# Causal attention followed by shared and top-2 routed experts

A Trainium2 kernel in raw Bass, and a series of changes to it. Each change is traced through the code, then its result is given.

The kernel normalises and projects 4096 rows in eight chunks, runs two-pass attention over two batches, and then runs a shared expert and 71 blocks of routed expert rows. Each engine has its own instruction stream, and explicit semaphores are what order the streams against each other. In attention the engines other than GpSimd walk one common `plan`: A items give score maxima, B items give the scores for the exponentials, PV items sum the values, and TR and OT items handle the maxima and the denominators. One SBUF buffer, `arena`, is carved first for the projections, again for attention over the same words, and finally filled with expert weights. Since regions are reused, a semaphore must show that the last reader of the old contents is done before the new writer starts.

## The inputs

The reference program's inputs, by name, type and shape:

~~~text
L0_attn_x: float32 [2, 2048, 512]
L0_attn_CQ_w: float32 [128, 512]
L0_attn_CQ_b: float32 [128]
L0_attn_CQC_w: float32 [0, 128]
L0_attn_CQC_b: float32 [0]
L0_attn_CQR_w: float32 [128, 512]
L0_attn_CQR_b: float32 [128]
L0_attn_CKV_w: float32 [128, 512]
L0_attn_CKV_b: float32 [128]
L0_attn_CKR_w: float32 [128, 512]
L0_attn_CKR_b: float32 [128]
L0_attn_CKC_w: float32 [0, 128]
L0_attn_CKC_b: float32 [0]
L0_attn_CV_w: float32 [128, 128]
L0_attn_CV_b: float32 [128]
L0_attn_OUT_w: float32 [512, 128]
L0_attn_OUT_b: float32 [512]
L0_ffn_gate_w: float32 [8, 512]
L0_ffn_w1: float32 [8, 512, 352]
L0_ffn_w2: float32 [8, 352, 512]
L0_ffn_w3: float32 [8, 512, 352]
L0_ffn_sw1: float32 [512, 352]
L0_ffn_sw2: float32 [352, 512]
L0_ffn_sw3: float32 [512, 352]
~~~

## The kernel

This version passes the check below. Parts that the changes do not touch are left out, as marked.

~~~python
import numpy as np
import concourse.bass as bass
from concourse import mybir
from contextlib import ExitStack
B, S, D = 2, 2048, 512
T = B * S
C = 128
NH, HD = 8, 16
E, H = 8, 352
TOP_K, ROUTED_SCALE = 2, 2.5
P = 128
DC = D // P
NT = T // P
TB = S // P
CH = 512
NCH = T // CH
CT = CH // P
QC = S // CH
HC = -(-H // P)
HP = HC * P
HL = H - (HC - 1) * P
G = 4
NG = NH // G
VW = 32
NB = TOP_K * T // P + E - 1
TERMS = [(0, 0), (0, 1), (1, 0), (1, 1), (0, 2), (2, 0)]
KR = len(TERMS) * HD
KM = KR + 3
N_RC = 4
EPS = 1e-5
NEG = -1e30
fp32, bf16, fp16, i32 = mybir.dt.float32, mybir.dt.bfloat16, mybir.dt.float16, mybir.dt.int32
ALU = mybir.AluOpType
ACT = mybir.ActivationFunctionType
AX = mybir.AxisListType
CONST = {}
_at = 0
for _n, _w in (("ident", P), ("iota_p", P), ("iota_b", NB), ("rev8", NT * E), ("iota_be", NB * E),
# ... lines 39 to 41 left out
CONST_W = _at
CB = {n: (i * P, (i + 1) * P) for i, n in enumerate(("ident", "mask", "mask_t", "before", "ones"))}
def constants():
# ... lines 45 to 49 left out
    put("rev8", np.tile(E - np.arange(E), NT)[None])
    put("iota_be", np.repeat(np.arange(NB), E)[None])
    put("token", np.tile(np.arange(NT) * P, TOP_K)[None] + np.arange(P)[:, None] - T)
# ... lines 53 to 69 left out
    return c, cb, rope
def run_steps(eng, count, body, u=2):
    for k in range(u):
        body(k, k)
    with eng.Fori(1, count // u - 1) as m:
        for q in range(u):
            body(m * u + q, 2 * u + q)
    for k in range(u * (count // u - 1), count):
        body(k, k)
def attention_plan():
# ... lines 80 to 105 left out
    def emit(w, item, side):
        plan.append(item)
        done[side] += w
        while due and due[0][0] <= done["a"] + done["b"]:
            plan.append(due.pop(0)[1])
    def later(distance, item):
        due.append((done["a"] + done["b"] + distance, item))
        due.sort(key=lambda x: x[0])
# ... lines 114 to 117 left out
            n = a_items[at][1][1]
            at += 1
            if at == len(a_items) or a_items[at][1][1] != n:
                plan.append(("NP", n, *chunks[n]))
                later(to_rows, ("TR", n, *chunks[n]))
        emit(w, item, "b")
        if item[0] == "OC":
            later(to_out, ("OT", *item[1:]))
    plan += [x[1] for x in due]
    spread, left = [], []
    for x, item in enumerate(plan):
        if item[0] in ("TR", "OT"):
            spread += left
            left = []
        spread.append(item)
        if item[0] == "OT":
            left = [("RC", item[1], q) for q in range(N_RC)]
        elif left and item[0] == "A":
            spread.append(left.pop(0))
        if not any(y[0] == "A" for y in plan[x:]):
            spread += left
            left = []
    return chunks, spread + left
def program(nc, io):
    ctx = ExitStack()
    with ctx:
        sb = lambda name, shape, dt=fp32: ctx.enter_context(nc.sbuf_tensor(name, shape, dt))
        sem = lambda name: ctx.enter_context(nc.semaphore(name))
        dram = lambda name, shape, dt=fp32: nc.dram_tensor(name, shape, dt, kind="Internal").ap()
        qk_parts = dram("qk_parts", [2, 3, C, T], bf16)
        v_rows = dram("v_rows", [T, NH * VW])
        attn_cols = dram("attn_cols", [C, T])
# ... lines 150 to 165 left out
        cursor = [0]
        def carve(words, dt=fp32):
            a = arena[:, cursor[0]:cursor[0] + words]
            cursor[0] += words
            assert cursor[0] <= sh_at
            return a if dt is fp32 else a.bitcast(dt)
# ... lines 172 to 175 left out
        rot = [carve(CH) for _ in range(2)]
        rest, rest_k = carve(CH), carve(CH)
        parts = [carve(2 * 3 * CH // 2, bf16).rearrange("p (a b n) -> p a b n", a=2, b=3) for _ in range(2)]
        v_out = [carve(CT * NH * VW).rearrange("p (t h w) -> p t h w", t=CT, h=NH) for _ in range(2)]
        w_in = carve(3 * D).rearrange("p (a n) -> p a n", a=3)
        w_t = carve(3 * D).rearrange("p (a c n) -> p a c n", a=3, c=DC)
        cv_w, cv_t = carve(C), carve(C)
        out_w = carve(DC * C).rearrange("p (c n) -> p c n", c=DC)
        gate_w = carve(D)
        constb_in = xn_t[1].rearrange("p c n -> p (c n)")[:, 0:5 * P]
        stack = lambda: carve(G * S // 2, bf16).rearrange("p (j n) -> p j n", j=G)
        beside = cursor[0]
        stack_q, stack_k = [stack()], [stack()]
        m_raw = carve(2 * 2 * G * CT).rearrange("p (a u i j) -> p a u i j", a=2, u=2, j=G)
        m_neg, m_rest = (carve(G * CT).rearrange("p (i j) -> p i j", j=G) for _ in range(2))
        m_parts = [carve(3 * G * CT // 2, bf16) for _ in range(2)]
        m_rows = [carve(CH // 2, bf16) for _ in range(2)]
        cursor[0] = 0
        for _ in range(1, NG):
            stack_q.append(stack())
            stack_k.append(stack())
        v_sb = [carve(TB * G * VW).rearrange("p (t j w) -> p t j w", t=TB, j=G) for _ in range(NG)]
        PS = 2 * G
        probs = carve(PS * CH).rearrange("p (s n) -> p s n", s=PS)
        o_sb = [carve(CH) for _ in range(2)]
        n_sb = [carve(CH) for _ in range(2)]
        inv_den = carve(CH)
        assert cursor[0] <= beside
        b_proj = sb("b_proj", [P, 3])
        b_v = sb("b_v", [P, C])
        stats = sb("stats", [P, CT, 6])
        mv = sb("mv", [P, CT, 2])
        rstd, var, newton = (sb(n, [P, CT]) for n in ("rstd", "var", "newton"))
        N_NORM = 14
        attn_cur = sb("attn_cur", [P, 2, P])
        xg = sb("xg", [P, 2, D])
        xg_t = sb("xg_t", [P, 2, DC, P])
# ... lines 213 to 225 left out
        GR = 4
# ... lines 227 to 236 left out
        psum = ctx.enter_context(nc.psum_tensor("psum", [P, 8, 512], fp32))
# ... lines 238 to 241 left out
        N_PW = 11
# ... lines 243 to 261 left out
        N_STACK = 2 * len(TERMS)
# ... lines 263 to 273 left out
        s_w, s_sw = sem("expert_weights_loaded"), sem("shared_weights_loaded")
        s_zero = sem("act_pad_zeroed")
        def pipe(tag):
            names = ("xg_ready", "xt", "xte", "up", "silu", "a", "at", "ate", "dn", "ye", "rows_0", "rows_1",
                     "stored_0", "stored_1")
            return {x: sem(f"{tag}_{x}") for x in names}
        sh, ro = pipe("shared"), pipe("routed")
        s_xr = [sem(f"x_row_loaded_{i}") for i in range(4)]
        s_ac = [sem(f"attention_tile_loaded_{i}") for i in range(2)]
        s_op, s_x1 = sem("out_projected"), sem("x1_ready")
        s_fl = sem("front_chain")
        s_xns = [sem(f"xn2_stored_{i}") for i in range(2)]
        s_lg, s_sig = sem("logits_ready"), sem("sigmoid_ready")
        s_r = sem("route_chain")
        s_sel, s_cnt = sem("selected_ready"), sem("counts_ready")
        s_oh, s_ohp = sem("one_hot_ready"), sem("one_hot_used")
        s_idx = sem("indices_ready")
        s_cur, s_curs = sem("gather_indices_copied"), sem("scatter_indices_copied")
        chunks, plan = attention_plan()
        NS = len(chunks)
        n_a, n_b, n_pv = (sum(x[0] == w for x in plan) for w in ("A", "B", "PV"))
        misc = [x[:2] for x in plan if x[0] in ("TR", "OT")]
        N_MISC = len(misc)
# ... lines 297 to 302 left out
        def wait_apart(eng, s, value):
            value = value if isinstance(value, int) else eng.to_reg(value)
            eng.wait_ge(s_c, 32)
            eng.wait_ge(s, value)
        block = ctx.enter_context(nc.Block())
        @block.sync
        def _(sp):
            sp.dma_start(const[:, :], io["const"]).then_inc(s_c, 16)
            sp.dma_start(constb_in, io["constb"]).then_inc(s_c, 16)
            for a, n in enumerate(("wq", "wk", "wc")):
                sp.dma_start(w_in[:, a, :], io[n]).then_inc(s_pw, 16)
            sp.dma_start(cv_w, io["wv"]).then_inc(s_pw, 16)
            sp.dma_start(out_w, io["wo"].rearrange("(c p) n -> p c n", p=P)).then_inc(s_pw, 16)
            sp.dma_start(gate_w[0:E, :], io["gate"]).then_inc(s_pw, 16)
            for a, n in enumerate(("bq", "bk", "bc")):
                sp.dma_start(b_proj[:, a:a + 1], io[n].rearrange("(p a) -> p a", a=1)).then_inc(s_pw, 16)
            sp.dma_start(b_v[:, :], io["bv"].rearrange("(a n) -> a n", a=1).broadcast_to([P, C])).then_inc(s_pw, 16)
            sp.dma_start(out_b[:, :], io["bo"].rearrange("(a n) -> a n", a=1).broadcast_to([P, D])).then_inc(s_pw, 16)
            def load_x(n, k):
                if k >= 2:
                    sp.wait_ge(s_xt, n - 1)
                sp.dma_start(x_in[k % 2], x_chunk[bass.ds(n, 1)].rearrange("a p t d -> p (a t) d")).then_inc(s_x[k % 2], 16)
            def load_stacks(b, g):
                for which, stack in enumerate((stack_q[g], stack_k[g])):
                    for r, term in enumerate(TERMS):
                        src = qk_parts[which, term[which], g * G * HD:(g + 1) * G * HD, b * S:(b + 1) * S]
                        sp.dma_start(stack[r * HD:(r + 1) * HD, :, :],
                                     src.rearrange("(j d) n -> d j n", j=G)).then_inc(s_stack[g], 16)
            def load_values(b):
                for g in range(NG):
                    sp.dma_start(v_sb[g].rearrange("p t j w -> p t (j w)"),
                                 v_tiles[:, b * TB:(b + 1) * TB, g * G * VW:(g + 1) * G * VW]).then_inc(s_vld, 16)
            def projections(n, k):
                if k < NCH - 2:
                    load_x(n + 2, k + 2)
                if k == NCH - 2:
                    for i in range(2):
                        sp.wait_ge(s_pst[i], 16 * 3 * (NCH - 2) // 2)
                    load_stacks(0, 0)
                sp.wait_ge(s_vout, n + 1)
                sp.dma_start(v_tiles[:, bass.ds(n * CT, CT)],
                             v_out[k % 2].rearrange("p t h w -> p t (h w)")).then_inc(s_pst[k % 2], 16)
                sp.wait_ge(s_parts, n + 1)
                sp.wait_ge(s_parts_k, n + 1)
                for a in range(2):
                    sp.dma_start(qk_parts[a][:, :, bass.ds(n * CH, CH)].rearrange("b p n -> p b n"),
                                 parts[k % 2][:, a]).then_inc(s_pst[k % 2], 16)
            load_x(0, 0)
            sp.dma_start(rope, io["rope"]).then_inc(s_rld, 16)
            load_x(1, 1)
            sp.dma_start(sh13[:, :, 0:H], io["sw1"].rearrange("(c p) n -> p c n", p=P)).then_inc(s_sw, 16)
            sp.dma_start(sh13[:, :, H + E:], io["sw3"].rearrange("(c p) n -> p c n", p=P)).then_inc(s_sw, 16)
            sp.dma_start(sh2[:, 0:HC - 1, :], io["sw2"][0:(HC - 1) * P].rearrange("(c p) n -> p c n", p=P)).then_inc(s_sw, 16)
            sp.dma_start(sh2[0:HL, HC - 1, :], io["sw2"][(HC - 1) * P:]).then_inc(s_sw, 16)
            run_steps(sp, NCH, projections)
            for i in range(2):
                sp.wait_ge(s_pst[i], 16 * 3 * NCH // 2)
            for k in range(3):
                sp.dma_start(x1[:, k, :], rows(io["x"], k)).then_inc(s_xr[k], 16)
            for b in range(B):
                load_stacks(b, 1)
                load_values(b)
                for item in plan:
                    if item[0] == "TR":
                        _, n, g, c = item
                        sp.wait_ge(s_me, b * N_MISC + misc.index(("TR", n)) + 1)
                        sp.dma_start(stack_q[g][KR:KM, :, c * CH:(c + 1) * CH],
                                     m_rows[n % 2][0:3 * G, :]).then_inc(s_mld[n % 2], 16)
                    if item[0] == "OT":
                        _, n, g, c = item
                        sp.wait_ge(s_att, b * NS + n + 1)
                        for j in range(G):
                            h = (g * G + j) * HD
                            sp.dma_start(attn_cols[h:h + HD, b * S + c * CH:b * S + (c + 1) * CH],
                                         n_sb[n % 2][j * VW:j * VW + HD, :]).then_inc(s_ast[n % 2], 16)
                        if b < B - 1 and n == QC - 1:
                            load_stacks(b + 1, 0)
                sp.wait_ge(s_pv, (b + 1) * n_pv)
            for i in range(2):
                sp.wait_ge(s_ast[i], 16 * G * B * NS // 2)
            def load_attn(n, k):
                if k >= 2:
                    sp.wait_ge(s_op, n - 1)
                sp.dma_start(attn_cur[:, k % 2, :], attn_cols[:, bass.ds(n * P, P)]).then_inc(s_ac[k % 2], 16)
            def load_row(n, k):
                if k >= 4:
                    sp.wait_ge(sh["ye"], n - 3)
                sp.dma_start(x1[:, k % 4, :], rows(io["x"], n)).then_inc(s_xr[k % 4], 16)
            def store_xn2(n, k):
                sp.wait_ge(sh["xg_ready"], n + 1)
                sp.dma_start(rows(xn2_rows, n), xg[:, k % 2, :]).then_inc(s_xns[k % 2], 16)
            def store_y(ss, dst, n, k):
                sp.wait_ge(ss["ye"], n + 1)
                sp.dma_start(rows(dst, n), y_sb[:, k % 2, :]).then_inc(ss[f"stored_{k % 2}"], 16)
            def load_expert(n, part):
                u13 = arena[:, bass.ds(n * (W13 * E // NT), W13)].rearrange("p (c n) -> p c n", c=DC)
                u2 = arena[:, bass.ds(n * (W2 * E // NT) + E * W13, W2)].rearrange("p (c n) -> p c n", c=HC)
                d, h = D * E // NT, H * E // NT
                room, rows_of = (
                    (u13[:, :, 0:H], w1_rows[bass.ds(n * d, D), :].rearrange("(c p) n -> p c n", p=P)),
                    (u13[:, :, H:], w3_rows[bass.ds(n * d, D), :].rearrange("(c p) n -> p c n", p=P)),
                    (u2[:, 0:HC - 1, :], w2_rows[bass.ds(n * h, (HC - 1) * P), :].rearrange("(c p) n -> p c n", p=P)),
                    (u2[0:HL, HC - 1, :], w2_rows[bass.ds(n * h + (HC - 1) * P, HL), :]))[part]
                sp.dma_start(room, rows_of).then_inc(s_w, 16)
            def shared(n, k):
                if k < NT - 3:
                    load_attn(n + 3, k + 3)
                if k < NT - 2:
                    store_xn2(n + 2, k + 2)
                if k >= 1:
                    store_y(sh, io["out"], n - 1, k - 1)
                if k < NT - 3:
                    load_row(n + 3, k + 3)
                load_expert(n - k % 4, k % 4)
            load_attn(0, 0)
            load_attn(1, 1)
            load_attn(2, 2)
            store_xn2(0, 0)
            store_xn2(1, 1)
            run_steps(sp, NT, shared, 4)
            store_y(sh, io["out"], NT - 1, NT - 1)
        @block.gpsimd
        def _(pool):
            def split_k(n, k):
                if k >= 2:
                    wait_apart(pool, s_pst[k % 2], 3 * used(n, k))
                if k >= 1:
                    wait_apart(pool, s_parts_k, n)
                wait_apart(pool, s_gel, 2 * n + 2)
                pt = parts[k % 2]
                nc.gpsimd.tensor_copy(pt[:, 1, 0, :], gel[1]).then_inc(s_split_k, 1)
                pool.wait_ge(s_split_k, 3 * n + 1)
                nc.gpsimd.tensor_tensor(rest_k, gel[1], pt[:, 1, 0, :], ALU.subtract).then_inc(s_split_k, 1)
                wait_apart(pool, s_split_k, 3 * n + 2)
                nc.gpsimd.tensor_copy(pt[:, 1, 1, :], rest_k).then_inc(s_split_k, 1)
                pool.wait_ge(s_split_k, 3 * n + 3)
                nc.gpsimd.tensor_tensor(pt[:, 1, 2, :], rest_k, pt[:, 1, 1, :], ALU.subtract).then_inc(s_parts_k, 1)
            nc.gpsimd.memset(act_sb[:, :, H:], 0.0).then_inc(s_zero, 1)
            for i in range(2):
                nc.gpsimd.memset(v_out[i][:, :, :, HD + 1:], 0.0).then_inc(s_vpad, 1)
                nc.gpsimd.memset(v_out[i][:, :, :, HD:HD + 1], 1.0).then_inc(s_vpad, 1)
            nc.gpsimd.memset(y_sb[:, 0, :], 0.0).then_inc(s_zero_y, 1)
            pool.wait_ge(s_zero_y, 1)
            for rows_of in (xn2_rows, io["out"]):
                pool.dma_start(rows_of[T:T + P, :], y_sb[:, 0, :]).then_inc(s_spare, 16)
            nc.gpsimd.memset(stack_k[0][KR:KM], 1.0).then_inc(s_kone, 1)
            pool.wait_ge(s_kone, 1)
            run_steps(pool, NCH, split_k)
            for i in range(2):
                pool.wait_ge(s_pst[i], 16 * 3 * NCH // 2)
            for g in range(1, NG):
                nc.gpsimd.memset(stack_k[g][KR:KM], 1.0).then_inc(s_kone, 1)
            pool.wait_ge(s_idx, 1)
            pool.wait_ge(s_spare, 32)
            for i in range(2):
                pool.wait_ge(s_xns[i], 16 * NT // 2)
            def gather(n, k):
                if k >= 2:
                    pool.wait_ge(ro["xt"], n - 1)
                nc.gpsimd.tensor_copy(cur_i[:, k % 2:k % 2 + 1], idx_i[:, bass.ds(n, 1)]).then_inc(s_cur, 1)
                wait_apart(pool, s_cur, n + 1)
                nc.gpsimd.indirect_dma_start(
                    out=xg[:, k % 2, :], out_offset=None, in_=xn2_rows[:, :],
                    in_offset=bass.IndirectOffsetOnAxis(ap=cur_i[:, k % 2:k % 2 + 1], axis=0),
                ).then_inc(ro[f"rows_{k % 2}"], 16)
            def scatter(n, k):
                pool.wait_ge(ro["ye"], n + 1)
                if k >= 1:
                    pool.wait_ge(ro[f"stored_{(k - 1) % 2}"], used(n - 1, k - 1) + 16)
                nc.gpsimd.tensor_copy(cur_s[:, k % 2:k % 2 + 1], idx_i[:, bass.ds(n, 1)]).then_inc(s_curs, 1)
                wait_apart(pool, s_curs, n + 1)
                nc.gpsimd.indirect_dma_start(
                    out=io["out"][:, :], out_offset=bass.IndirectOffsetOnAxis(ap=cur_s[:, k % 2:k % 2 + 1], axis=0),
                    in_=y_sb[:, k % 2, :], in_offset=None, compute_op=ALU.add,
                ).then_inc(ro[f"stored_{k % 2}"], 16)
            def routed(n, k):
                if k < NB - 2:
                    gather(n + 2, k + 2)
                if k >= 2:
                    scatter(n - 2, k - 2)
            gather(0, 0)
            gather(1, 1)
            for i in range(2):
                pool.wait_ge(sh[f"stored_{i}"], 16 * NT // 2)
            run_steps(pool, NB, routed)
            scatter(NB - 2, NB - 2)
            scatter(NB - 1, NB - 1)
            for i in range(2):
                pool.wait_ge(ro[f"stored_{i}"], 16 * ((NB + 1 - i) // 2))
        @block.scalar
        def _(act):
            act.wait_ge(s_pw, 16 * N_PW)
            for a in range(3):
                act.wait_ge(s_wt, a + 1)
# ... lines 497 to 502 left out
            def xt_copy(n, k):
                act.wait_ge(s_xt, n + 1)
                if k >= 2:
                    act.wait_ge(s_pk, n - 1)
                for c in range(DC):
                    i = nc.scalar.copy(xn_t[k % 2][:, c, :], psum[:, c, :])
                i.then_inc(s_xte, 1)
            def projections(n, k):
                act.wait_ge(s_pc, n + 1)
# ... lines 512 to 546 left out
                def xt_copy(n, k):
                    act.wait_ge(ss["xt"], n + 1)
                    if k >= 2:
                        act.wait_ge(ss["up"], n - 1)
                    nc.scalar.copy(xg_t[:, k % 2], psum[:, 0, :].rearrange("p (c n) -> p c n", c=DC)).then_inc(ss["xte"], 1)
                def at_copy(n, k):
                    act.wait_ge(ss["at"], n + 1)
                    if k >= 2:
                        act.wait_ge(ss["dn"], n - 1)
                    nc.scalar.copy(act_t[:, k % 2], psum[:, 5, 0:HP].rearrange("p (c n) -> p c n", c=HC)).then_inc(ss["ate"], 1)
                def step(n, k):
                    if k < count - 1:
                        xt_copy(n + 1, k + 1)
                    if k >= 1:
                        at_copy(n - 1, k - 1)
                    act.wait_ge(ss["up"], n + 1)
                    if k >= 1:
                        act.wait_ge(ss["a"], n)
                    nc.scalar.activation(silu[:, :], psum[:, 1 + k % 2, 0:H], ACT.Silu).then_inc(ss["silu"], 1)
# ... lines 566 to 573 left out
        def _(pe):
            pe.wait_ge(s_c, 32)
            pe.wait_ge(s_pw, 16 * N_PW)
            for a in range(3):
                for c in range(DC):
# ... lines 579 to 587 left out
            def transposes(n, k):
                pe.wait_ge(s_xn, n + 1)
                if k >= 1:
                    pe.wait_ge(s_xte, n)
                for c in range(DC):
                    for t in range(CT):
                        i = nc.tensor.transpose(psum[:, c, t * P:(t + 1) * P], x_in[k % 2][:, t, c * P:(c + 1) * P], ident)
                i.then_inc(s_xt, 1)
            def projections(n, k):
                pe.wait_ge(s_xte, n + 1)
                for which, bank, done in ((2, 6, s_pc), (0, 4, s_pq), (1, 5, s_pk)):
                    if k >= 1 and which == 2:
                        pe.wait_ge(s_gc, n)
                    elif k >= 1:
                        pe.wait_ge(s_rope, 2 * n - 1 + which)
                    for c in range(DC):
                        i = nc.tensor.matmul(psum[:, bank, :], w_t[:, which, c, :], xn_t[k % 2][:, c, :],
# ... lines 605 to 608 left out
                pe.wait_ge(s_gc, n + 1)
                if k >= 1:
                    pe.wait_ge(s_vout, n)
                for t in range(CT):
                    i = nc.tensor.matmul(psum[:, 7, t * P:(t + 1) * P], gel[2][:, t * P:(t + 1) * P], cv_t, start=True, stop=True)
                i.then_inc(s_vp, 1)
            pe.wait_ge(s_wte, 6)
            transposes(0, 0)
            run_steps(pe, NCH, projections)
            pe.wait_ge(s_cb, 1)
            pe.wait_ge(s_xte, NCH)
            with pe.Fori(0, B) as b:
                at_a = at_b = at_pv = at_m = 0
                for item in plan:
                    if item[0] == "A":
                        _, n, g, c, i, j, u = item
                        if i == j == u == 0:
                            pe.wait_ge(s_stack[g], (b + 1) * (16 * N_STACK))
                        qt = c * CT + i
                        if at_a >= 2:
# ... lines 629 to 631 left out
                        for k0 in range(2 * CH * u, end, CH):
                            w = min(CH, end - k0)
                            diagonal = k0 + w == (qt + 1) * P
                            ins = nc.tensor.matmul(psum[:, bank, 0:w], stack_q[g][0:KR, j, qt * P:(qt + 1) * P],
                                                   stack_k[g][0:KR, j, k0:k0 + w], start=True, stop=not diagonal)
                            if diagonal:
                                ins = nc.tensor.matmul(psum[:, bank, w - P:w], identb, cbf("mask"), start=False, stop=True)
                            bank += 1
                        ins.then_inc(s_a, 1)
                        at_a += 1
                    if item[0] == "B":
                        _, n, g, c, kt, j = item
                        if at_b == 0:
                            pe.wait_ge(s_kone, NG)
                        if kt == j == 0:
                            pe.wait_ge(s_mld[n % 2], b * (16 * NS // 2) + 16 * (n // 2 + 1))
                        d = max(kt - c * CT, 0)
                        if at_b >= 2:
                            pe.wait_ge(s_e, b * n_b + at_b - 1)
                        bank = 4 + at_b % 2
                        diagonal = kt >= c * CT
                        ins = nc.tensor.matmul(psum[:, bank, 0:CH - d * P], stack_k[g][0:KM, j, kt * P:(kt + 1) * P],
                                               stack_q[g][0:KM, j, c * CH + d * P:(c + 1) * CH], start=True, stop=not diagonal)
                        if diagonal:
                            ins = nc.tensor.matmul(psum[:, bank, 0:P], identb, cbf("mask_t"), start=False, stop=True)
                        ins.then_inc(s_b, 1)
                        at_b += 1
                    if item[0] == "PV":
# ... lines 660 to 662 left out
                        if kt == 0 and n >= 1:
                            pe.wait_ge(s_oe, b * NS + n)
                        if at_pv == 0:
                            pe.wait_ge(s_vld, (b + 1) * (16 * NG))
                        pe.wait_ge(s_e, b * n_b + (at_pv + 1) * G)
                        for j in range(G):
                            ins = nc.tensor.matmul(psum[VW * j:VW * (j + 1), 6, d * P:], v_sb[g][:, kt, j, :],
                                                   probs[:, (at_pv * G + j) % PS, d * P:], start=kt == 0, stop=kt == last)
                        ins.then_inc(s_pv, 1)
                        at_pv += 1
                    if item[0] in ("TR", "OT"):
                        n = item[1]
                        if at_m == 0:
                            pe.wait_ge(s_vout, NCH)
                            pe.wait_ge(s_rope, 2 * NCH)
                        if at_m >= 1:
                            pe.wait_ge(s_me, b * N_MISC + at_m)
                        at_m += 1
                    if item[0] == "TR":
                        pe.wait_ge(s_np, b * NS + n + 1)
                        for i in range(CT):
                            ins = nc.tensor.transpose(m_bank[:, i * P:(i + 1) * P], m_parts[n % 2][:, i * 3 * G:(i + 1) * 3 * G], identb)
                        ins.then_inc(s_m, 1)
                    if item[0] == "OT":
                        pe.wait_ge(s_oe, b * NS + n + 1)
                        nc.tensor.matmul(psum[:, 7, :], cf("den"), o_sb[n % 2], start=True, stop=True).then_inc(s_m, 1)
                pe.wait_ge(s_ar, (b + 1) * n_a)
                pe.wait_ge(s_e, (b + 1) * n_b)
                pe.wait_ge(s_oe, (b + 1) * NS)
                pe.wait_ge(s_me, (b + 1) * N_MISC)
            def experts(ss, count, shared, u):
                def front(n, k):
                    pe.wait_ge(s_ac[k % 2], used(n, k) + 16)
                    if k >= 1:
                        pe.wait_ge(s_x1, n)
                    nc.tensor.matmul(psum[:, 7, :], attn_cur[:, k % 2, :], out_wt[:, :], start=True, stop=True).then_inc(s_op, 1)
                def xt(n, k):
                    if shared:
                        pe.wait_ge(ss["xg_ready"], n + 1)
                    else:
                        pe.wait_ge(ss[f"rows_{k % 2}"], used(n, k) + 16)
                    if k >= 1:
                        pe.wait_ge(ss["xte"], n)
                    for c in range(DC):
                        i = nc.tensor.transpose(psum[:, 0, c * P:(c + 1) * P], xg[:, k % 2, c * P:(c + 1) * P], ident)
                    i.then_inc(ss["xt"], 1)
                def at(n, k):
                    pe.wait_ge(ss["a"], n + 1)
                    if k >= 1:
                        pe.wait_ge(ss["ate"], n)
                    for c in range(HC):
                        i = nc.tensor.transpose(psum[:, 5, c * P:(c + 1) * P], act_sb[:, k % 2, c * P:(c + 1) * P], ident)
                    i.then_inc(ss["at"], 1)
# ... lines 716 to 730 left out
                def down(n, k, e):
                    pe.wait_ge(ss["ate"], n + 1)
                    if k >= 1:
                        pe.wait_ge(ss["ye"], n)
                    for c in range(HC):
                        r = P if c < HC - 1 else HL
                        rhs = sh2[0:r, c, :] if shared else w2[0:r, bass.ds(e, 1), c, :].rearrange("p a n -> p (a n)")
                        i = nc.tensor.matmul(psum[:, 6, :], act_t[0:r, k % 2, c, :], rhs, start=c == 0, stop=c == HC - 1)
                    i.then_inc(ss["dn"], 1)
                def expert(n):
                    return None if shared else pe.value_load(eid_i[0:1, bass.ds(n, 1)], min_val=0, max_val=E - 1)
                def step(n, k):
                    if shared and k < count - 2:
                        front(n + 2, k + 2)
                    if k < count - 1:
                        xt(n + 1, k + 1)
                    if k >= 1:
                        at(n - 1, k - 1)
                    up(n, k, expert(n))
                    if k >= 1:
                        down(n - 1, k - 1, expert(n - 1))
# ... lines 752 to 763 left out
            def one_hot(n, k):
                pe.wait_ge(s_oh, n + 1)
                for r in range(GR):
                    i = nc.tensor.matmul(psum[:, 0, 0:2 * NB], oh_row[:, k % 2, r, :], oh_blk[:, k % 2, r].rearrange("p a n -> p (a n)"),
                                         start=k == 0 and r == 0, stop=k == TOP_K * NT // GR - 1 and r == GR - 1)
                i.then_inc(s_ohp, 1)
# ... lines 770 to 774 left out
        def _(dve):
            def link(ins, s, value):
                ins.then_inc(s, 1)
                dve.wait_ge(s, value)
            def norm_stats(tiles, s, at):
                for t, x in enumerate(tiles):
                    i = nc.vector.bn_stats(stats[:, t, :], x)
                i.then_inc(s, 1)
                wait_apart(dve, s, at + 1)
                for t in range(len(tiles)):
                    i = nc.vector.bn_aggr(mv[:, t, :], stats[:, t, :])
                link(i, s, at + 2)
                m = len(tiles)
                v, y, t = var[:, 0:m], rstd[:, 0:m], newton[:, 0:m]
                link(nc.vector.tensor_scalar(v, mv[:, 0:m, 1], EPS, None, ALU.add), s, at + 3)
                link(nc.vector.tensor_scalar(t.bitcast(i32), v.bitcast(i32), 1, None, ALU.arith_shift_right), s, at + 4)
                link(nc.vector.tensor_scalar(y.bitcast(i32), t.bitcast(i32), -1.0, float(0x5f3759df), ALU.mult, ALU.add), s, at + 5)
                for i in range(3):
                    link(nc.vector.scalar_tensor_tensor(t, y, -0.5, y, ALU.mult, ALU.mult), s, at + 6 + 3 * i)
                    link(nc.vector.tensor_tensor(t, t, v, ALU.mult), s, at + 7 + 3 * i)
                    link(nc.vector.scalar_tensor_tensor(y, t, 1.5, y, ALU.add, ALU.mult), s, at + 8 + 3 * i)
            def norm(n, k):
                dve.wait_ge(s_x[k % 2], used(n, k) + 16)
                if k >= 1:
                    dve.wait_ge(s_xn, n)
                norm_stats([x_in[k % 2][:, t, :] for t in range(CT)], s_ln, N_NORM * n)
                for t in range(CT):
                    i = nc.vector.tensor_scalar(x_in[k % 2][:, t, :], x_in[k % 2][:, t, :], mv[:, t, 0:1], rstd[:, t:t + 1],
                                                ALU.subtract, ALU.mult)
                i.then_inc(s_xn, 1)
            def projections(n, k):
# ... lines 806 to 809 left out
                for a, (bank, done) in enumerate(((4, s_pq), (5, s_pk))):
# ... lines 811 to 820 left out
                    link(nc.vector.scalar_tensor_tensor(rest[half:C, :], psum[0:half, bank, :], b_proj[0:half, a:a + 1],
                                                        rope[0:half, 1, at], ALU.add, ALU.mult), s_half, 2 * n + a + 1)
                    nc.vector.tensor_tensor(rot[a], rot[a], rest, ALU.add).then_inc(s_rope, 1)
                dve.wait_ge(s_vp, n + 1)
                if k >= 2:
                    dve.wait_ge(s_pst[k % 2], 3 * used(n, k))
                for t in range(CT):
                    i = nc.vector.tensor_tensor(v_out[k % 2][:, t, :, 0:HD],
                                                psum[:, 7, t * P:(t + 1) * P].rearrange("p (h w) -> p h w", h=NH),
                                                b_v[:, :].rearrange("p (h w) -> p h w", h=NH), ALU.add)
                i.then_inc(s_vout, 1)
                dve.wait_ge(s_gel, 2 * n + 1)
                dve.wait_ge(s_rope, 2 * n + 2)
                pt = parts[k % 2]
                link(nc.vector.tensor_copy(pt[:, 0, 0, :], gel[0]), s_split, 3 * n + 1)
# ... lines 836 to 838 left out
            dve.wait_ge(s_c, 32)
            nc.vector.tensor_copy(constb[:, :], constb_in).then_inc(s_cb, 1)
            dve.wait_ge(s_pw, 16 * N_PW)
            dve.wait_ge(s_vpad, 4)
            norm(0, 0)
            dve.wait_ge(s_rld, 16)
            run_steps(dve, NCH, projections)
            with dve.Fori(0, B) as b:
                at_a = at_m = links = 0
                n_links = 4 * NS
                for item in plan:
                    if item[0] == "A":
# ... lines 851 to 854 left out
                        src = psum[:, bank:bank + 2, :].rearrange("p a n -> p (a n)")[:, 0:w]
                        nc.vector.tensor_reduce(m_raw[:, n % 2, u, i, j:j + 1], src, AX.X, ALU.max).then_inc(s_ar, 1)
                        at_a += 1
                    if item[0] == "NP":
# ... lines 859 to 864 left out
                            link(nc.vector.tensor_tensor(m_neg, raw[0], raw[1], ALU.max), s_npc, at + 1)
                        else:
                            link(nc.vector.tensor_copy(m_neg, raw[0]), s_npc, at + 1)
                        link(nc.vector.tensor_scalar(mp[:, 0], m_neg, -1.0, None, ALU.mult), s_npc, at + 2)
                        link(nc.vector.scalar_tensor_tensor(m_rest, m_neg, -1.0, mp[:, 0], ALU.mult, ALU.subtract), s_npc, at + 3)
                        link(nc.vector.tensor_copy(mp[:, 1], m_rest), s_npc, at + 4)
                        nc.vector.tensor_tensor(mp[:, 2], m_rest, mp[:, 1], ALU.subtract).then_inc(s_np, 1)
                        links += 4
                    if item[0] in ("TR", "OT"):
                        at_m += 1
                    if item[0] == "TR":
                        n = item[1]
                        dve.wait_ge(s_m, b * N_MISC + at_m)
                        if n >= 2:
                            dve.wait_ge(s_mld[n % 2], b * (16 * NS // 2) + 16 * (n // 2))
                        nc.vector.tensor_copy(m_rows[n % 2][0:3 * G, :], m_bank).then_inc(s_me, 1)
                    if item[0] == "RC":
                        _, n, q = item
                        if q == 0:
                            dve.wait_ge(s_m, b * N_MISC + at_m)
                            if n >= 1:
                                dve.wait_ge(s_att, b * NS + n)
                        part = slice(q * CH // N_RC, (q + 1) * CH // N_RC)
                        ins = nc.vector.reciprocal(inv_den[:, part], psum[:, 7, part])
                        if q == N_RC - 1:
                            link(ins, s_me, b * N_MISC + at_m)
                            if n >= 2:
                                dve.wait_ge(s_ast[n % 2], b * (16 * G * NS // 2) + 16 * G * (n // 2))
                            nc.vector.tensor_tensor(n_sb[n % 2], o_sb[n % 2], inv_den, ALU.mult).then_inc(s_att, 1)
                dve.wait_ge(s_att, (b + 1) * NS)
                for i in range(2):
                    dve.wait_ge(s_mld[i], (b + 1) * (16 * NS // 2))
                    dve.wait_ge(s_ast[i], (b + 1) * (16 * G * NS // 2))
            dve.wait_ge(s_zero, 1)
            dve.wait_ge(s_spare, 32)
            def experts(ss, count, shared, u):
                def front(n, k):
                    row = x1[:, k % 4, :]
                    dve.wait_ge(s_op, n + 1)
                    dve.wait_ge(s_xr[k % 4], used4(n, k) + 16)
                    link(nc.vector.tensor_tensor(row, row, psum[:, 7, :], ALU.add), s_x1, n + 1)
                    link(nc.vector.tensor_tensor(row, row, out_b[:, :], ALU.add), s_fl, (N_NORM + 1) * n + 1)
                    norm_stats([row], s_fl, (N_NORM + 1) * n + 1)
                    if k >= 2:
                        dve.wait_ge(ss["xt"], n - 1)
                        dve.wait_ge(s_xns[k % 2], used(n, k))
                    nc.vector.tensor_scalar(xg[:, k % 2, :], row, mv[:, 0, 0:1], rstd[:, 0:1],
                                            ALU.subtract, ALU.mult).then_inc(ss["xg_ready"], 1)
                def gated(n, k):
                    dve.wait_ge(ss["silu"], n + 1)
                    if k >= 2:
                        dve.wait_ge(ss["at"], n - 1)
                    nc.vector.tensor_tensor(act_sb[:, k % 2, 0:H], psum[:, 3 + k % 2, 0:H], silu[:, :], ALU.mult).then_inc(ss["a"], 1)
                    if shared:
                        nc.vector.tensor_copy(logits[:, bass.ds(n, 1), :].rearrange("p a e -> p (a e)"),
                                              psum[:, 1 + k % 2, H:H + E]).then_inc(s_lg, 1)
                def y(n, k):
                    dve.wait_ge(ss["dn"], n + 1)
                    if k >= 2:
                        dve.wait_ge(ss[f"stored_{k % 2}"], used(n, k))
                    if shared:
                        i = nc.vector.tensor_tensor(y_sb[:, k % 2, :], x1[:, k % 4, :], psum[:, 6, :], ALU.add)
                    else:
                        i = nc.vector.tensor_scalar(y_sb[:, k % 2, :], psum[:, 6, :], w_slot[:, bass.ds(n, 1)], None, ALU.mult)
                    i.then_inc(ss["ye"], 1)
                def step(n, k):
                    if shared and k < count - 2:
                        front(n + 2, k + 2)
                    gated(n, k)
                    if k >= 1:
                        y(n - 1, k - 1)
# ... lines 936 to 943 left out
            r_at = [0]
            def step(ins):
                r_at[0] += 1
                link(ins, s_r, r_at[0])
# ... lines 948 to 1001 left out
            def one_hot(n, k):
                if k >= 2:
                    dve.wait_ge(s_ohp, n - 1)
                for r in range(GR):
                    col = bass.ds(n * GR + r, 1)
                    nc.vector.tensor_scalar(oh_row[:, k % 2, r, :], cf("iota_p"), slot_f[:, 1, col], None, ALU.is_equal)
                    for a, value in enumerate((token_rel, weight)):
                        i = nc.vector.tensor_scalar(oh_blk[:, k % 2, r, a, :], cf("iota_b"), slot_f[:, 2, col], value[:, col],
                                                    ALU.is_equal, ALU.mult)
                i.then_inc(s_oh, 1)
# ... lines 1012 to 1016 left out
_INS = {"L0_attn_x": "x", "L0_attn_CQR_w": "wq", "L0_attn_CQR_b": "bq", "L0_attn_CKR_w": "wk", "L0_attn_CKR_b": "bk",
# ... lines 1018 to 1020 left out
def kernel(**inputs):
    import concourse.bacc as bacc
    from concourse.bass_utils import run_bass_kernel_spmd
    nc = bacc.Bacc("TRN2", target_bir_lowering=False, num_devices=1)
    arrays = {short: np.ascontiguousarray(inputs[name]) for name, short in _INS.items()}
    arrays["x"] = arrays["x"].reshape(T, D)
    arrays["const"], arrays["constb"], arrays["rope"] = constants()
    io = {n: nc.dram_tensor(f"in_{n}", a.shape, mybir.dt.from_np(a.dtype), kind="ExternalInput").ap() for n, a in arrays.items()}
    io["out"] = nc.dram_tensor("out_rows", [T + P, D], fp32, kind="ExternalOutput").ap()
    program(nc, io)
    r = run_bass_kernel_spmd(nc, [{f"in_{n}": a for n, a in arrays.items()}], core_ids=[0])
    return r.results[0]["out_rows"][0:T].reshape(B, S, D)
~~~

## The check

Each version is built for the chip and then run in the instruction-level simulator with its race detector on. The run must end, and the outputs must be finite and agree with the reference within bounds. A version can fail by a data race (a PSUM bank conflict among them), a semaphore race, a deadlock, NaN or inf, wrong values, a read of memory that it has not written, or a refusal by the build. The simulator fills memory that was never written with NaN and refuses most reads of bytes that still belong to an earlier tile.

## Change 1, to the kernel above

~~~diff
--- before.py
+++ after.py
@@ -615,8 +615,10 @@
             pe.wait_ge(s_wte, 6)
             transposes(0, 0)
             run_steps(pe, NCH, projections)
+            pe.wait_ge(s_kone, NG)
             pe.wait_ge(s_cb, 1)
-            pe.wait_ge(s_xte, NCH)
+            pe.wait_ge(s_vout, NCH)
+            pe.wait_ge(s_rope, 2 * NCH)
             with pe.Fori(0, B) as b:
                 at_a = at_b = at_pv = at_m = 0
                 for item in plan:
@@ -641,8 +643,6 @@
                         at_a += 1
                     if item[0] == "B":
                         _, n, g, c, kt, j = item
-                        if at_b == 0:
-                            pe.wait_ge(s_kone, NG)
                         if kt == j == 0:
                             pe.wait_ge(s_mld[n % 2], b * (16 * NS // 2) + 16 * (n // 2 + 1))
                         d = max(kt - c * CT, 0)
@@ -672,9 +672,6 @@
                         at_pv += 1
                     if item[0] in ("TR", "OT"):
                         n = item[1]
-                        if at_m == 0:
-                            pe.wait_ge(s_vout, NCH)
-                            pe.wait_ge(s_rope, 2 * NCH)
                         if at_m >= 1:
                             pe.wait_ge(s_me, b * N_MISC + at_m)
                         at_m += 1
~~~

The change moves the tensor engine's waits on s_kone, s_vout and s_rope from inside the attention loop to just before it, and drops the wait there on s_xte. Two things are to be checked: whether the scalar engine's last xt_copy reads of PSUM precede the first A matmul into those banks, and whether s_kone, s_vout and s_rope reach the awaited values without any attention work from the tensor engine.

`run_steps(pe, NCH, projections)` ends with n = 7, since NCH = 4096 / 512 = 8. The first line of that body, `pe.wait_ge(s_xte, n + 1)`, already requires s_xte >= 8. `xt_copy` puts its increment on the last of four copies out of banks 0 to 3, and ScalarE's queue is strict FIFO. PE has therefore seen the end of the eighth copy before it reaches any A matmul, and the dropped wait repeated that value.

s_kone gets one increment from the memset of `stack_k[0][KR:KM]` and one for g = 1, because NG = 2. The second follows Pool's waits for s_pst[i] >= 192: four chunks per parity, three stores each, 16 per store. SP issues those stores on s_vout, s_parts and s_parts_k, which come from the projection bodies of DVE and Pool. s_vout rises once per chunk to 8 and s_rope twice per chunk to 16.

PE has issued all of its projections by then, so no producer stands behind these waits. The counts never fall, so waiting once before the `Fori` covers both trips and every B, TR and OT.

Verdict: it passes the check.

Result: the version passed the check.

## Change 2, to the kernel above

~~~diff
--- before.py
+++ after.py
@@ -280,6 +280,7 @@
         sh, ro = pipe("shared"), pipe("routed")
         s_xr = [sem(f"x_row_loaded_{i}") for i in range(4)]
         s_ac = [sem(f"attention_tile_loaded_{i}") for i in range(2)]
+        s_xb = sem("x_row_and_bias_ready")
         s_op, s_x1 = sem("out_projected"), sem("x1_ready")
         s_fl = sem("front_chain")
         s_xns = [sem(f"xn2_stored_{i}") for i in range(2)]
@@ -452,6 +453,11 @@
                 pool.wait_ge(s_pst[i], 16 * 3 * NCH // 2)
             for g in range(1, NG):
                 nc.gpsimd.memset(stack_k[g][KR:KM], 1.0).then_inc(s_kone, 1)
+            def add_bias(n, k):
+                wait_apart(pool, s_xr[k % 4], used4(n, k) + 16)
+                nc.gpsimd.tensor_tensor(x1[:, k % 4, :], x1[:, k % 4, :], out_b[:, :], ALU.add).then_inc(s_xb, 1)
+            pool.wait_ge(s_pw, 16 * N_PW)
+            run_steps(pool, NT, add_bias, 4)
             pool.wait_ge(s_idx, 1)
             pool.wait_ge(s_spare, 32)
             for i in range(2):
@@ -901,10 +907,9 @@
                 def front(n, k):
                     row = x1[:, k % 4, :]
                     dve.wait_ge(s_op, n + 1)
-                    dve.wait_ge(s_xr[k % 4], used4(n, k) + 16)
+                    dve.wait_ge(s_xb, n + 1)
                     link(nc.vector.tensor_tensor(row, row, psum[:, 7, :], ALU.add), s_x1, n + 1)
-                    link(nc.vector.tensor_tensor(row, row, out_b[:, :], ALU.add), s_fl, (N_NORM + 1) * n + 1)
-                    norm_stats([row], s_fl, (N_NORM + 1) * n + 1)
+                    norm_stats([row], s_fl, N_NORM * n)
                     if k >= 2:
                         dve.wait_ge(ss["xt"], n - 1)
                         dve.wait_ge(s_xns[k % 2], used(n, k))
~~~

The change moves the out_b addition from front on the vector engine to a new GpSimd loop, add_bias, which signals s_xb. Two things are to be checked: whether each x1 slot passes from load_row to add_bias to front and back with every access ordered, and whether the s_fl values awaited in front match the increments made per row.

`add_bias` waits for s_xr[k % 4], adds `out_b` in place and steps s_xb; `front` waits for s_xb >= n + 1. `load_row` waits for sh["ye"] >= n - 3, so y(n - 4) has read the slot. On s_fl, `norm_stats` makes 1 + 1 + 3 + 9 = 14 increments a row, and `N_NORM * n` matches them now that the bias link is gone.

What remains is the first add against the Pool instruction in front of it, the memset of `stack_k[1][KR:KM]`. KR = 6 * 16 = 96, so that memset covers partitions 96 to 98, and the add covers all 128. Between them Pool waits for s_pw, s_c and s_xr[0], which are loads issued by SP and independent of the memset. The earlier narrow memset is followed by `pool.wait_ge(s_kone, 1)`; this one is not.

The Trainium skill (GPSIMD Engine Reference) says that consecutive Pool instructions are no barrier between Q7 cores. Likely another core writes the narrow memset, and it and core 6 with its share of the add can be unordered writers into the same 16 partitions. `stack_k[1]` and `x1` are different bytes, but the race detector refuses two Q7 cores writing the same 16 partitions at the same time: a data race by the check.

Verdict: it fails with a data race.

Result: the version failed with a data race.

~~~text
RaceCondition: Serialization hazard (Pool instruction with Q7 core 0 writing SBUF partitions 96-111 then Pool instruction with Q7 core 6 writing SBUF partitions 96-111): the earlier instruction is Pool instruction #47 and engine Pool is only synchronized with Pool instructions through #46 when the current instruction issues; two Q7 cores both reading, or both writing, the same 16 SBUF partitions at the same time can corrupt data and hang the Pool engine (seen on trn2 hardware). Make the Pool engine wait for the earlier instruction's completion before it issues the current one.
Earlier instruction:
I-694 :  PL Memset wait:S[parts_stored_1]>=192 out=[dt.bfloat16@arena_set+7534592:[[78400, 3], [1, 8192]]] mode=Const constant=16256  update:S[k_ones_set]++1
Current instruction:
[cut]
~~~

## Change 3, to the kernel above

~~~diff
--- before.py
+++ after.py
@@ -26,7 +26,6 @@
 TERMS = [(0, 0), (0, 1), (1, 0), (1, 1), (0, 2), (2, 0)]
 KR = len(TERMS) * HD
 KM = KR + 3
-N_RC = 4
 EPS = 1e-5
 NEG = -1e30
 fp32, bf16, fp16, i32 = mybir.dt.float32, mybir.dt.bfloat16, mybir.dt.float16, mybir.dt.int32
@@ -124,20 +123,7 @@
         if item[0] == "OC":
             later(to_out, ("OT", *item[1:]))
     plan += [x[1] for x in due]
-    spread, left = [], []
-    for x, item in enumerate(plan):
-        if item[0] in ("TR", "OT"):
-            spread += left
-            left = []
-        spread.append(item)
-        if item[0] == "OT":
-            left = [("RC", item[1], q) for q in range(N_RC)]
-        elif left and item[0] == "A":
-            spread.append(left.pop(0))
-        if not any(y[0] == "A" for y in plan[x:]):
-            spread += left
-            left = []
-    return chunks, spread + left
+    return chunks, plan
 def program(nc, io):
     ctx = ExitStack()
     with ctx:
@@ -394,16 +380,15 @@
             def store_y(ss, dst, n, k):
                 sp.wait_ge(ss["ye"], n + 1)
                 sp.dma_start(rows(dst, n), y_sb[:, k % 2, :]).then_inc(ss[f"stored_{k % 2}"], 16)
-            def load_expert(n, part):
+            def load_expert(n):
                 u13 = arena[:, bass.ds(n * (W13 * E // NT), W13)].rearrange("p (c n) -> p c n", c=DC)
                 u2 = arena[:, bass.ds(n * (W2 * E // NT) + E * W13, W2)].rearrange("p (c n) -> p c n", c=HC)
                 d, h = D * E // NT, H * E // NT
-                room, rows_of = (
-                    (u13[:, :, 0:H], w1_rows[bass.ds(n * d, D), :].rearrange("(c p) n -> p c n", p=P)),
-                    (u13[:, :, H:], w3_rows[bass.ds(n * d, D), :].rearrange("(c p) n -> p c n", p=P)),
-                    (u2[:, 0:HC - 1, :], w2_rows[bass.ds(n * h, (HC - 1) * P), :].rearrange("(c p) n -> p c n", p=P)),
-                    (u2[0:HL, HC - 1, :], w2_rows[bass.ds(n * h + (HC - 1) * P, HL), :]))[part]
-                sp.dma_start(room, rows_of).then_inc(s_w, 16)
+                sp.dma_start(u13[:, :, 0:H], w1_rows[bass.ds(n * d, D), :].rearrange("(c p) n -> p c n", p=P)).then_inc(s_w, 16)
+                sp.dma_start(u13[:, :, H:], w3_rows[bass.ds(n * d, D), :].rearrange("(c p) n -> p c n", p=P)).then_inc(s_w, 16)
+                sp.dma_start(u2[:, 0:HC - 1, :],
+                             w2_rows[bass.ds(n * h, (HC - 1) * P), :].rearrange("(c p) n -> p c n", p=P)).then_inc(s_w, 16)
+                sp.dma_start(u2[0:HL, HC - 1, :], w2_rows[bass.ds(n * h + (HC - 1) * P, HL), :]).then_inc(s_w, 16)
             def shared(n, k):
                 if k < NT - 3:
                     load_attn(n + 3, k + 3)
@@ -413,7 +398,8 @@
                     store_y(sh, io["out"], n - 1, k - 1)
                 if k < NT - 3:
                     load_row(n + 3, k + 3)
-                load_expert(n - k % 4, k % 4)
+                if k % 4 == 0:
+                    load_expert(n)
             load_attn(0, 0)
             load_attn(1, 1)
             load_attn(2, 2)
@@ -424,11 +410,11 @@
         @block.gpsimd
         def _(pool):
             def split_k(n, k):
+                pool.wait_ge(s_gel, 2 * n + 2)
                 if k >= 2:
-                    wait_apart(pool, s_pst[k % 2], 3 * used(n, k))
+                    pool.wait_ge(s_pst[k % 2], 3 * used(n, k))
                 if k >= 1:
-                    wait_apart(pool, s_parts_k, n)
-                wait_apart(pool, s_gel, 2 * n + 2)
+                    pool.wait_ge(s_parts_k, n)
                 pt = parts[k % 2]
                 nc.gpsimd.tensor_copy(pt[:, 1, 0, :], gel[1]).then_inc(s_split_k, 1)
                 pool.wait_ge(s_split_k, 3 * n + 1)
@@ -446,7 +432,6 @@
             for rows_of in (xn2_rows, io["out"]):
                 pool.dma_start(rows_of[T:T + P, :], y_sb[:, 0, :]).then_inc(s_spare, 16)
             nc.gpsimd.memset(stack_k[0][KR:KM], 1.0).then_inc(s_kone, 1)
-            pool.wait_ge(s_kone, 1)
             run_steps(pool, NCH, split_k)
             for i in range(2):
                 pool.wait_ge(s_pst[i], 16 * 3 * NCH // 2)
@@ -871,26 +856,20 @@
                         nc.vector.tensor_tensor(mp[:, 2], m_rest, mp[:, 1], ALU.subtract).then_inc(s_np, 1)
                         links += 4
                     if item[0] in ("TR", "OT"):
+                        n = item[1]
+                        dve.wait_ge(s_m, b * N_MISC + at_m + 1)
                         at_m += 1
                     if item[0] == "TR":
-                        n = item[1]
-                        dve.wait_ge(s_m, b * N_MISC + at_m)
                         if n >= 2:
                             dve.wait_ge(s_mld[n % 2], b * (16 * NS // 2) + 16 * (n // 2))
                         nc.vector.tensor_copy(m_rows[n % 2][0:3 * G, :], m_bank).then_inc(s_me, 1)
-                    if item[0] == "RC":
-                        _, n, q = item
-                        if q == 0:
-                            dve.wait_ge(s_m, b * N_MISC + at_m)
-                            if n >= 1:
-                                dve.wait_ge(s_att, b * NS + n)
-                        part = slice(q * CH // N_RC, (q + 1) * CH // N_RC)
-                        ins = nc.vector.reciprocal(inv_den[:, part], psum[:, 7, part])
-                        if q == N_RC - 1:
-                            link(ins, s_me, b * N_MISC + at_m)
-                            if n >= 2:
-                                dve.wait_ge(s_ast[n % 2], b * (16 * G * NS // 2) + 16 * G * (n // 2))
-                            nc.vector.tensor_tensor(n_sb[n % 2], o_sb[n % 2], inv_den, ALU.mult).then_inc(s_att, 1)
+                    if item[0] == "OT":
+                        if n >= 1:
+                            dve.wait_ge(s_att, b * NS + n)
+                        link(nc.vector.reciprocal(inv_den, psum[:, 7, :]), s_me, b * N_MISC + at_m)
+                        if n >= 2:
+                            dve.wait_ge(s_ast[n % 2], b * (16 * G * NS // 2) + 16 * G * (n // 2))
+                        nc.vector.tensor_tensor(n_sb[n % 2], o_sb[n % 2], inv_den, ALU.mult).then_inc(s_att, 1)
                 dve.wait_ge(s_att, (b + 1) * NS)
                 for i in range(2):
                     dve.wait_ge(s_mld[i], (b + 1) * (16 * NS // 2))
~~~

The change replaces the spread RC items with one reciprocal per OT, issues each expert's four loads together, reorders split_k's first waits without wait_apart, and drops a GpSimd wait on s_kone. Two things are to be checked: whether every wait in split_k still takes effect before the instruction it guards, and whether the memset of stack_k[0][KR:KM] stays ordered before its readers.

In `split_k` the waits for s_gel, s_pst[k % 2] and s_parts_k all stand in front of the first `tensor_copy`, in whatever order, so that copy starts only after all of them. `wait_apart` added a wait for s_c >= 32, the constant loads, which `split_k` does not read. The later waits on s_split_k are untouched.

The memset of `stack_k[0][KR:KM]` has its reader in B, and `pe.wait_ge(s_kone, NG)` still precedes that matmul. Its other neighbour is on Pool itself. KR = 96 and KM = 99, so it writes partitions 96 to 98, and the next Pool instruction is the `tensor_copy` of split_k(0, 0) over all 128 partitions. With k = 0 that copy waits only for s_gel >= 2. Pool's preceding wait, s_zero_y, is older than the memset, and the deleted `pool.wait_ge(s_kone, 1)` was the one wait between the two that covered the memset.

The Trainium skill (GPSIMD Engine Reference) says that a Q7 core goes on to the next instruction once its own share is done. Likely another core writes the memset, and it and core 6 with its part of the copy can be unordered writers there. `stack_k[0]` and `parts` are different bytes, but the race detector refuses two Q7 cores writing the same 16 partitions at the same time, which is a data race by the check.

Verdict: it fails with a data race.

Result: the version failed with a data race.

~~~text
RaceCondition: Serialization hazard (Pool instruction with Q7 core 0 writing SBUF partitions 96-111 then Pool instruction with Q7 core 6 writing SBUF partitions 96-111): the earlier instruction is Pool instruction #13 and engine Pool is only synchronized with Pool instructions through #10 when the current instruction issues; two Q7 cores both reading, or both writing, the same 16 SBUF partitions at the same time can corrupt data and hang the Pool engine (seen on trn2 hardware). Make the Pool engine wait for the earlier instruction's completion before it issues the current one.
Earlier instruction:
I-573 :  PL Memset out=[dt.bfloat16@arena_set+7585280:[[78400, 3], [1, 8192]]] mode=Const constant=16256  update:S[k_ones_set]++1
Current instruction:
[cut]
~~~

## Change 4, to the kernel above

~~~diff
--- before.py
+++ after.py
@@ -182,14 +182,10 @@
         cv_w, cv_t = carve(C), carve(C)
         out_w = carve(DC * C).rearrange("p (c n) -> p c n", c=DC)
         gate_w = carve(D)
-        constb_in = xn_t[1].rearrange("p c n -> p (c n)")[:, 0:5 * P]
+        constb_in = carve(5 * P)
         stack = lambda: carve(G * S // 2, bf16).rearrange("p (j n) -> p j n", j=G)
         beside = cursor[0]
         stack_q, stack_k = [stack()], [stack()]
-        m_raw = carve(2 * 2 * G * CT).rearrange("p (a u i j) -> p a u i j", a=2, u=2, j=G)
-        m_neg, m_rest = (carve(G * CT).rearrange("p (i j) -> p i j", j=G) for _ in range(2))
-        m_parts = [carve(3 * G * CT // 2, bf16) for _ in range(2)]
-        m_rows = [carve(CH // 2, bf16) for _ in range(2)]
         cursor[0] = 0
         for _ in range(1, NG):
             stack_q.append(stack())
@@ -200,6 +196,10 @@
         o_sb = [carve(CH) for _ in range(2)]
         n_sb = [carve(CH) for _ in range(2)]
         inv_den = carve(CH)
+        m_raw = carve(2 * 2 * G * CT).rearrange("p (a u i j) -> p a u i j", a=2, u=2, j=G)
+        m_neg, m_rest = (carve(G * CT).rearrange("p (i j) -> p i j", j=G) for _ in range(2))
+        m_parts = [carve(3 * G * CT // 2, bf16) for _ in range(2)]
+        m_rows = [carve(CH // 2, bf16) for _ in range(2)]
         assert cursor[0] <= beside
         b_proj = sb("b_proj", [P, 3])
         b_v = sb("b_v", [P, C])
~~~

The change gives constb_in its own arena space and carves m_raw, m_neg, m_rest, m_parts and m_rows after inv_den, in the region shared with projection buffers. Two things are to be checked: whether every access to the projection buffers under m_raw and its neighbours ends before the vector engine first writes there, and whether the new carving satisfies the bounds set by beside and sh_at.

In the second carve the stacks take 8192 words, `v_sb` 4096, `probs` 4096, `o_sb` and `n_sb` 1024 each and `inv_den` 512, so `m_raw` now starts at word 18,944. In the first carve `x_in`, `xn_t` and `rope` take 4096 each by their uses, `gel` 1536, `rot` 1024, the two rests 1024 and `parts` 3072. `v_out[0]` therefore also starts at 18,944.

SP's store of chunk 6 reads `v_out[0]` and takes s_pst[0] from 144 to 160. DVE's last wait on s_pst[0], before refilling that buffer for chunk 6, covers chunks 0, 2 and 4: 3 * 48 = 144. The first A uses g = 0, whose `load_stacks(0, 0)` SP issues at k = NCH - 2 after waiting for only 144, ahead of that store. DVE's first `tensor_reduce` into `m_raw` can thus run while the store still reads: a data race.

The bounds hold. `m_rows` ends at 19,600, below `beside`, and the first carve loses 656 words and gains 640, so its end moves 16 words away from `sh_at`.

Verdict: it fails with a data race.

Result: the version failed with a data race.

~~~text
RaceCondition: Single-core race (core 0)
WRITE(arena) without proper synchronization with prior op READ(arena) that updates parts_stored_0 to 160, but this WRITE only waited on parts_stored_0 >= 144. The prior op is SDMA packets on HWDGE queue of SP (qSPDynamicHW) engines 0,1,2,3,4,5,6,7,8,9,10,11,12,13,14,15 (#56 on engine 0).
Prior Instruction I-170 :  SP DMACopy wait:S[v_ready]>=7 out=[dt.float32@v_rows_set+786432:[[256, 128], [32768, 4], [1, 256]]] in=[dt.float32@arena_set+18944:[[39200, 128], [256, 4], [1, 256]]] queue=qSPDynamicHW mode=Copy oob_is_err=True cce_op=AluOpType.bypass single_packet=False ant_dge_precooked=True  update:S[parts_stored_0]+=16
[cut]
~~~

## Change 5, to the kernel above

~~~diff
--- before.py
+++ after.py
@@ -26,7 +26,6 @@
 TERMS = [(0, 0), (0, 1), (1, 0), (1, 1), (0, 2), (2, 0)]
 KR = len(TERMS) * HD
 KM = KR + 3
-N_RC = 4
 EPS = 1e-5
 NEG = -1e30
 fp32, bf16, fp16, i32 = mybir.dt.float32, mybir.dt.bfloat16, mybir.dt.float16, mybir.dt.int32
@@ -124,20 +123,7 @@
         if item[0] == "OC":
             later(to_out, ("OT", *item[1:]))
     plan += [x[1] for x in due]
-    spread, left = [], []
-    for x, item in enumerate(plan):
-        if item[0] in ("TR", "OT"):
-            spread += left
-            left = []
-        spread.append(item)
-        if item[0] == "OT":
-            left = [("RC", item[1], q) for q in range(N_RC)]
-        elif left and item[0] == "A":
-            spread.append(left.pop(0))
-        if not any(y[0] == "A" for y in plan[x:]):
-            spread += left
-            left = []
-    return chunks, spread + left
+    return chunks, plan
 def program(nc, io):
     ctx = ExitStack()
     with ctx:
@@ -394,16 +380,15 @@
             def store_y(ss, dst, n, k):
                 sp.wait_ge(ss["ye"], n + 1)
                 sp.dma_start(rows(dst, n), y_sb[:, k % 2, :]).then_inc(ss[f"stored_{k % 2}"], 16)
-            def load_expert(n, part):
+            def load_expert(n):
                 u13 = arena[:, bass.ds(n * (W13 * E // NT), W13)].rearrange("p (c n) -> p c n", c=DC)
                 u2 = arena[:, bass.ds(n * (W2 * E // NT) + E * W13, W2)].rearrange("p (c n) -> p c n", c=HC)
                 d, h = D * E // NT, H * E // NT
-                room, rows_of = (
-                    (u13[:, :, 0:H], w1_rows[bass.ds(n * d, D), :].rearrange("(c p) n -> p c n", p=P)),
-                    (u13[:, :, H:], w3_rows[bass.ds(n * d, D), :].rearrange("(c p) n -> p c n", p=P)),
-                    (u2[:, 0:HC - 1, :], w2_rows[bass.ds(n * h, (HC - 1) * P), :].rearrange("(c p) n -> p c n", p=P)),
-                    (u2[0:HL, HC - 1, :], w2_rows[bass.ds(n * h + (HC - 1) * P, HL), :]))[part]
-                sp.dma_start(room, rows_of).then_inc(s_w, 16)
+                sp.dma_start(u13[:, :, 0:H], w1_rows[bass.ds(n * d, D), :].rearrange("(c p) n -> p c n", p=P)).then_inc(s_w, 16)
+                sp.dma_start(u13[:, :, H:], w3_rows[bass.ds(n * d, D), :].rearrange("(c p) n -> p c n", p=P)).then_inc(s_w, 16)
+                sp.dma_start(u2[:, 0:HC - 1, :],
+                             w2_rows[bass.ds(n * h, (HC - 1) * P), :].rearrange("(c p) n -> p c n", p=P)).then_inc(s_w, 16)
+                sp.dma_start(u2[0:HL, HC - 1, :], w2_rows[bass.ds(n * h + (HC - 1) * P, HL), :]).then_inc(s_w, 16)
             def shared(n, k):
                 if k < NT - 3:
                     load_attn(n + 3, k + 3)
@@ -413,7 +398,8 @@
                     store_y(sh, io["out"], n - 1, k - 1)
                 if k < NT - 3:
                     load_row(n + 3, k + 3)
-                load_expert(n - k % 4, k % 4)
+                if k % 4 == 0:
+                    load_expert(n)
             load_attn(0, 0)
             load_attn(1, 1)
             load_attn(2, 2)
@@ -871,26 +857,20 @@
                         nc.vector.tensor_tensor(mp[:, 2], m_rest, mp[:, 1], ALU.subtract).then_inc(s_np, 1)
                         links += 4
                     if item[0] in ("TR", "OT"):
+                        n = item[1]
+                        dve.wait_ge(s_m, b * N_MISC + at_m + 1)
                         at_m += 1
                     if item[0] == "TR":
-                        n = item[1]
-                        dve.wait_ge(s_m, b * N_MISC + at_m)
                         if n >= 2:
                             dve.wait_ge(s_mld[n % 2], b * (16 * NS // 2) + 16 * (n // 2))
                         nc.vector.tensor_copy(m_rows[n % 2][0:3 * G, :], m_bank).then_inc(s_me, 1)
-                    if item[0] == "RC":
-                        _, n, q = item
-                        if q == 0:
-                            dve.wait_ge(s_m, b * N_MISC + at_m)
-                            if n >= 1:
-                                dve.wait_ge(s_att, b * NS + n)
-                        part = slice(q * CH // N_RC, (q + 1) * CH // N_RC)
-                        ins = nc.vector.reciprocal(inv_den[:, part], psum[:, 7, part])
-                        if q == N_RC - 1:
-                            link(ins, s_me, b * N_MISC + at_m)
-                            if n >= 2:
-                                dve.wait_ge(s_ast[n % 2], b * (16 * G * NS // 2) + 16 * G * (n // 2))
-                            nc.vector.tensor_tensor(n_sb[n % 2], o_sb[n % 2], inv_den, ALU.mult).then_inc(s_att, 1)
+                    if item[0] == "OT":
+                        if n >= 1:
+                            dve.wait_ge(s_att, b * NS + n)
+                        link(nc.vector.reciprocal(inv_den, psum[:, 7, :]), s_me, b * N_MISC + at_m)
+                        if n >= 2:
+                            dve.wait_ge(s_ast[n % 2], b * (16 * G * NS // 2) + 16 * G * (n // 2))
+                        nc.vector.tensor_tensor(n_sb[n % 2], o_sb[n % 2], inv_den, ALU.mult).then_inc(s_att, 1)
                 dve.wait_ge(s_att, (b + 1) * NS)
                 for i in range(2):
                     dve.wait_ge(s_mld[i], (b + 1) * (16 * NS // 2))
~~~

The change replaces the spread RC items with one full-width reciprocal at each OT and issues all four loads of an expert at every fourth shared step. Two things are to be checked: whether the vector engine's s_m wait at each OT can be met by work not queued behind it, and whether load_expert's four destinations in arena are free when written, with s_w counts matching its waiters.

PE, DVE, the scalar engine and SP walk one `plan` in order, and an OT is queued only once its chunk's OC is placed, so the items it rests on stand earlier. PE's OT waits for s_oe from that chunk and for s_me >= b * N_MISC + at_m, DVE's previous TR or OT. Earlier PE items need DVE reductions, s_np or s_me from items that also precede this OT in DVE's queue. The value `at_m + 1` counts this OT's own matmul, and the reciprocal then brings s_me to the same number. `inv_den` is rewritten after s_att >= b * NS + n, once the previous multiply has read it.

`load_expert(n)` runs at n = 0, 4, ..., 28: eight slots, each written once, by the same loads in the same order. s_w gains 64 per expert and 512 in all, as with one load per step, and no load comes later.

Before step 0, `load_attn(2, 2)` waits for s_op >= 1, which only `front` increments, after PE's attention loop. That loop ends by waiting for all of s_ar, s_e, s_oe and s_me, and SP has waited for every s_pv and s_ast. The destinations are free.

Verdict: it passes the check.

Result: the version passed the check.
